# A change to a kernel

A Trainium2 kernel in raw Bass. Each change is traced through the code before it is run; then its result is given, and at the end why.

## The inputs

From the reference program:

~~~python
kernel_name = 'mk_gps_d1_gnn_r8_2e20fa'
~~~

The reference program's inputs, by name, type and shape:

~~~text
x: float32 [12500, 256]
src: int32 [212500]
dst: int32 [212500]
edge_weight: float32 [212500]
L0_gnn_W1: float32 [256, 256]
L0_gnn_b1: float32 [256]
L0_gnn_W2: float32 [256, 256]
L0_gnn_b2: float32 [256]
L0_gnn_eps: float32 [1]
L0_mix_w_qkv: float32 [768, 256, 5]
L0_mix_bn_gamma: float32 [768]
L0_mix_bn_beta: float32 [768]
L0_mix_w_dw: float32 [768, 1, 5]
L0_mix_w_pw: float32 [768, 32, 1]
L0_mix_w_res: float32 [256, 512, 1]
L0_mix_b_res: float32 [256]
L0_ffn_attention_mask: float32 [8, 1, 1, 512]
L0_ffn_wr: float32 [256, 1]
L0_ffn_br: float32 [1]
L0_ffn_w1: float32 [256, 1024]
L0_ffn_b1: float32 [1024]
L0_ffn_w2: float32 [1024, 256]
L0_ffn_b2: float32 [256]
~~~

## The kernel

This version passes the check below. Parts that the changes do not touch are left out, as marked.

~~~python
from contextlib import ExitStack
import numpy as np
import concourse.bass as bass
from concourse import mybir
ALU = mybir.AluOpType
ACT = mybir.ActivationFunctionType
F32 = mybir.dt.float32
I32 = mybir.dt.int32
AX_X = mybir.AxisListType.X
P = 128
D = 256
C = 2
QC = 6
HID = 1024
HC = HID // P
RING = 12
G = 7
LN_EPS = 1e-5
TINY = 1e-18
BALL = float(np.float32(1.0 - 1e-5))
AMAX = float(np.arctanh(np.float64(np.float32(1.0 - 1e-5))))
ATT_EPS = 1e-15
BIG = 1.0e6
LOWEST = -3.0e38
class Link:
    def __init__(self, eng, sem, per, i):
        self.eng, self.sem, self.per, self.n, self.i = eng, sem, per, 0, i
    def __call__(self, ins):
        self.n += 1
        ins.then_inc(self.sem, 1)
        self.eng.wait_ge(self.sem, self.i * self.per + self.n)
    def close(self):
        assert self.n == self.per, (self.n, self.per)
def build(nc, a, out):
    x, src, dst, ew = a["x"], a["src"], a["dst"], a["edge_weight"]
    N, E = x.shape[0], src.shape[0]
    NT = -(-N // P)
    NS = NT // 2
    LAST = N - (NT - 1) * P
    ET = -(-E // P)
    EC = -(-ET // P)
    FULL, TAIL = E // P, E % P
    SLOTS = -(-E // (NT * P)) + 1
    STEP_SLOTS = 2 * SLOTS
    TURNS = STEP_SLOTS // RING
    TW = EC * P + SLOTS
    TOP = N // 2 - 1
    QT = -(-TOP // P)
    QW = QT + (QT % 2)
    assert NT % (2 * G) == 0 and STEP_SLOTS % RING == 0 and TAIL
    with ExitStack() as ctx:
        def sb(name, shape, dt=F32):
            return ctx.enter_context(nc.sbuf_tensor(name, shape, dt))
        def psum(name, shape, dt=F32):
            return ctx.enter_context(nc.psum_tensor(name, shape, dt))
        def sem(name):
            return ctx.enter_context(nc.semaphore(name))
        def dram(name, shape, dt=F32):
            return nc.dram_tensor(name, shape, dt, kind="Internal").ap()
# ... lines 60 to 64 left out
        h0T = resident[:, :].rearrange("p (c n) -> p c n", c=C)
# ... lines 66 to 95 left out
        h0_sums = sb("h0_sums", [P, C, NT])
        route_w = sb("route_w", [P, NT])
        work = sb("work", [P, 10688])
        def view(base, at, *shape):
            n = 1
            for s in shape:
                n *= s
            v = base[:, at:at + n]
            if len(shape) == 2:
                v = v.rearrange("p (a b) -> p a b", b=shape[1])
            if len(shape) == 3:
                v = v.rearrange("p (a b c) -> p a b c", b=shape[1], c=shape[2])
            return v
# ... lines 109 to 153 left out
            def load(dst_ap, src_ap):
                act.dma_start(dst_ap, src_ap).then_inc(params_landed, 16)
# ... lines 156 to 190 left out
        N_CONST = 9
        def counted(eng, s, reg, by=1):
            eng.wait_ge(s, eng.snap(reg, min_val=1, max_val=1 << 20))
            eng.reg_add(reg, reg, by)
# ... lines 195 to 230 left out
        def tables_tensor(pe):
            pe.wait_ge(consts_ready, N_CONST)
            pe.wait_ge(ends_ready, 1)
            for k in range(2):
                nc.tensor.transpose(banks[k][0:EC, 0:P], ends[:, k, :], ident[:, :]).then_inc(ends_turned, 1)
            for k in range(3 * EC):
                if k < 2:
                    pe.wait_ge(ends_out, k + 1)
                if k >= 3:
                    pe.wait_ge(table_col, k - 2)
                nc.tensor.transpose(banks[k % 3][:, 0:P], rows[:, k // EC, k % EC, :], ident[:, :]
                                    ).then_inc(row_turned, 1)
        xb = [view(work, 1792 * h, G, D) for h in range(2)]
        hb = [view(work, 3584 + 1792 * h, G, D) for h in range(2)]
        st = [view(work, 7168 + 200 * h, 200) for h in range(2)]
        x_landed = [sem(f"x_landed{h}") for h in range(2)]
        xlast_clear, s0_ready = sem("xlast_clear"), sem("s0_ready")
        xn_ready, xn_stored = sem("xn_ready"), [sem(f"xn_stored{h}") for h in range(2)]
        ln_in, ln_out, h0_ready = sem("ln_in"), sem("ln_out"), sem("h0_ready")
        h0_turned, h0T_ready, gram_used = sem("h0_turned"), sem("h0T_ready"), sem("gram_used")
        gram_done = sem("gram_done")
        norm_link = sem("norm_link")
        NG = NT // G
        qkv_flat = qkv[:, :, :, :, :].rearrange("p a b c d -> p a (b c d)")
        turn_bank = [banks[0][:, 0:D], banks[1][:, 0:D], banks[2][:, 0:D], banks[3][:, 0:D],
                     qkv_flat[:, 0, 0:D], qkv_flat[:, 1, 0:D], qkv_flat[:, 2, 0:D]]
        gram = banks[4]
        NORM_LINKS = 9
        var_ready, rsqrt_seed = sem("var_ready"), sem("rsqrt_seed")
        act_norm_link = sem("act_norm_link")
        def norm_cols(h):
            pair = [view(st[h], 56 + 16 * q, 2, 8)[:, :, 0:G] for q in range(3)]
            return pair + [st[h][:, 104 + 8 * q:104 + 8 * q + G] for q in range(4)]
        def newton(v, link, y, x_, t):
            link(v.tensor_tensor(t, y, y, ALU.mult))
            link(v.scalar_tensor_tensor(t, t, -0.5, x_, ALU.mult, ALU.mult))
            link(v.scalar_tensor_tensor(y, t, 1.5, y, ALU.add, ALU.mult))
        def node_rows(t, first, n):
            if isinstance(first, int):
                r = t[first * P:(first + n) * P, :]
            else:
                r = t[bass.ds(first * P, n * P), :]
            return r.rearrange("(t p) d -> p t d", p=P)
        def norm_sync(sp):
            def load(g, h):
                sp.dma_start(xb[h], node_rows(x, g * G, G)).then_inc(x_landed[h], 16)
            def store(g, h):
                sp.wait_ge(xn_ready, g + 1)
                sp.dma_start(node_rows(xn_dram, g * G, G), xb[h]).then_inc(xn_stored[h], 16)
            load(0, 0)
            load(1, 1)
            with sp.Fori(0, NG // 2 - 2) as u:
                for h in range(2):
                    store(u * 2 + h, h)
                sp.wait_ge(h0_ready, u * (2 * G) + 2 * G)
                for h in range(2):
                    sp.wait_ge(xn_stored[h], u * 16 + 16)
                    load(u * 2 + (h + 2), h)
            for h in range(2):
                store(NG - 4 + h, h)
            sp.wait_ge(xn_stored[0], 16 * (NG // 2 - 1))
            sp.wait_ge(h0_ready, (NG - 3) * G)
            load(NG - 2, 0)
            sp.wait_ge(xn_stored[1], 16 * (NG // 2 - 1))
            sp.wait_ge(h0_ready, (NG - 2) * G)
            sp.dma_start(xb[1][:, 0:G - 1], node_rows(x, (NG - 1) * G, G - 1)).then_inc(x_landed[1], 16)
            sp.wait_ge(xlast_clear, 1)
            sp.dma_start(xb[1][0:LAST, G - 1], x[(NT - 1) * P:N, :]).then_inc(x_landed[1], 16)
            store(NG - 2, 0)
            store(NG - 1, 1)
        stats_ready = sem("stats_ready")
        def norm_vector(dve, stats_turn):
            v = nc.vector
            def step(g, h, landed):
                link = Link(dve, norm_link, NORM_LINKS, g)
                stats = view(st[h], 0, G, 6)
                mv = view(st[h], 42, G, 2)
                var, y, t, num, den, ln, s0 = norm_cols(h)
                dve.wait_ge(x_landed[h], landed)
                for k in range(G - 1):
                    v.bn_stats(stats[:, k], xb[h][:, k])
                v.bn_stats(stats[:, G - 1], xb[h][:, G - 1]).then_inc(stats_ready, 1)
                counted(dve, stats_ready, stats_turn)
                for k in range(G - 1):
                    v.bn_aggr(mv[:, k], stats[:, k])
                link(v.bn_aggr(mv[:, G - 1], stats[:, G - 1]))
                v.tensor_scalar(var[:, 0], mv[:, :, 1], LN_EPS, None, ALU.add)
                v.tensor_scalar(var[:, 1], mv[:, :, 1], TINY, None, ALU.add).then_inc(var_ready, 1)
                dve.wait_ge(rsqrt_seed, g + 1)
                newton(v, link, y, var, t)
                for k in range(G):
                    ins = v.tensor_scalar(xb[h][:, k], xb[h][:, k], mv[:, k, 0:1], y[:, 0, k:k + 1],
                                          ALU.subtract, ALU.mult)
                ins.then_inc(xn_ready, 1)
                v.tensor_tensor(t[:, 0], var[:, 1], y[:, 1], ALU.mult)
                link(v.tensor_tensor(t[:, 1], var[:, 0], y[:, 0], ALU.mult))
                v.scalar_tensor_tensor(num, t[:, 0], float(D) ** 0.5, y[:, 0], ALU.mult, ALU.mult)
                link(v.scalar_tensor_tensor(s0, t[:, 1], float(D) ** -0.5, y[:, 1], ALU.mult, ALU.mult))
                link(v.tensor_scalar(num, num, 1e-15, BALL, ALU.max, ALU.min))
                link(v.tensor_scalar(den, num, -1.0, 1.0, ALU.mult, ALU.add))
                link(v.reciprocal(den, den))
                v.scalar_tensor_tensor(num, num, 1.0, den, ALU.add, ALU.mult).then_inc(ln_in, 1)
                dve.wait_ge(ln_out, g + 1)
                v.scalar_tensor_tensor(s0, ln, 0.5, s0, ALU.mult, ALU.mult).then_inc(s0_ready, 1)
                link.close()
            with dve.Fori(0, NG // 2 - 1) as u:
                step(u * 2, 0, u * 16 + 16)
                step(u * 2 + 1, 1, u * 16 + 16)
            dve.wait_ge(xn_stored[1], 16 * (NG // 2 - 1))
            dve.wait_ge(h0_ready, (NG - 2) * G)
            v.memset(xb[1][:, G - 1], 0.0).then_inc(xlast_clear, 1)
            step(NG - 2, 0, 16 * (NG // 2))
            step(NG - 1, 1, 16 * (NG // 2 + 1))
        def norm_scalar(act):
            turned = act.alloc_register("turned")
            act.reg_mov(turned, 1)
            with act.Fori(0, NG // 2) as u:
                for h in range(2):
                    g = u * 2 + h
                    var, y, t, num, den, ln, s0 = norm_cols(h)
                    link = Link(act, act_norm_link, 1, g)
                    act.wait_ge(var_ready, g + 1)
                    link(nc.scalar.activation(t, var, ACT.Ln))
                    nc.scalar.activation(y, t, ACT.Exp, scale=-0.5).then_inc(rsqrt_seed, 1)
                    link.close()
                    act.wait_ge(ln_in, g + 1)
                    nc.scalar.activation(ln, num, ACT.Ln).then_inc(ln_out, 1)
                    act.wait_ge(s0_ready, g + 1)
                    act.wait_ge(gram_used, u * (2 * G) + h * G)
                    for k in range(G):
                        nc.scalar.activation(hb[h][:, k], xb[h][:, k], ACT.Copy, scale=s0[:, k:k + 1]
                                             ).then_inc(h0_ready, 1)
                    for k in range(G):
                        counted(act, h0_turned, turned)
                        t = g * G + k
                        for c in range(C):
                            ins = nc.scalar.activation(h0T[:, c, bass.ds(t * P, P)], turn_bank[k][:, c * P:(c + 1) * P],
                                                       ACT.Copy, accum_out=h0_sums[:, c, bass.ds(t, 1)])
                        ins.then_inc(h0T_ready, 1)
        def norm_tensor(pe):
            for b in range(4):
                nc.tensor.matmul(gram[:, b * P:(b + 1) * P], zeros[:, :], zeros[:, :], start=(b == 0), stop=False,
                                 skip_group_check=True)
            def step(g, h, first):
                for k in range(G):
                    pe.wait_ge(h0_ready, g * G + (k + 1))
                    if not first:
                        pe.wait_ge(h0T_ready, g * G + (k + 1 - G))
                    for c in range(C):
                        ins = nc.tensor.transpose(turn_bank[k][:, c * P:(c + 1) * P], hb[h][:, k, c * P:(c + 1) * P],
                                                  ident[:, :])
                    ins.then_inc(h0_turned, 1)
                    for c in range(C):
                        ins = nc.tensor.matmul(gram[:, c * D:(c + 1) * D], hb[h][:, k, c * P:(c + 1) * P], hb[h][:, k],
                                               start=False, stop=False, skip_group_check=True)
                    ins.then_inc(gram_used, 1)
            step(0, 0, True)
            step(1, 1, False)
            with pe.Fori(1, NG // 2) as u:
                step(u * 2, 0, False)
                step(u * 2 + 1, 1, False)
            nc.tensor.matmul(gram[:, 0:P], zeros[:, :], zeros[:, :], start=False, stop=True,
                             skip_group_check=True).then_inc(gram_done, 1)
# ... lines 394 to 400 left out
        def bn_scalar(act):
            link = Link(act, act_bn_link, 1, 0)
            act.wait_ge(bn_var_ready, 1)
            link(nc.scalar.activation(bn_t[:, 40:46], bn_t[:, 16:22], ACT.Ln))
            nc.scalar.activation(bn_y, bn_t[:, 40:46], ACT.Exp, scale=-0.5).then_inc(bn_seed, 1)
        act_bn_link = sem("act_bn_link")
        gw_banks = [[banks[0][:, :], banks[1][:, 0:D]], [banks[2][:, :], banks[3][:, 0:D]]]
        def bn_vector(dve):
# ... lines 409 to 411 left out
            for h in range(2):
                dve.wait_ge(xn_stored[h], 16 * (NG // 2))
            dve.wait_ge(h0T_ready, NT)
            dve.wait_ge(gram_used, NT)
            link(v.tensor_reduce(mean, h0_sums[:, :, :], AX_X, ALU.add))
            v.tensor_scalar(mean, mean, 1.0 / N, None, ALU.mult)
# ... lines 418 to 441 left out
        def bn_tensor(pe):
            pe.wait_ge(gram_read, 1)
            pe.wait_ge(params_landed, 16 * n_params)
            pe.wait_ge(h0T_ready, NT)
            for c in range(C):
                for part, (o, n) in enumerate(((0, 512), (512, 256))):
# ... lines 448 to 514 left out
        mix_link, tail_link = sem("mix_link"), sem("tail_link")
        def after(eng, s, v):
            if not (isinstance(v, int) and v <= 0):
                eng.wait_ge(s, v)
        def row_range(t, first, n):
            return t[bass.ds(first, n), :] if not isinstance(first, int) else t[first:first + n, :]
        def remainder(eng, t, body):
            lo = eng.value_load(bounds[0:1, bass.ds(t * 3 + 1, 1)], min_val=0, max_val=ET + SLOTS)
            hi = eng.value_load(bounds[0:1, bass.ds(t * 3 + 2, 1)], min_val=0, max_val=ET)
            with eng.If(lo < hi):
                with eng.Fori(lo, hi) as m:
                    body(m)
        def main_sync(sp):
            def load_xn(i, h):
                after(sp, sup_ready, i * 2 + (h - 1))
                sp.dma_start(xnin[h], row_range(xn_dram, i * (2 * P) + h * P, P)).then_inc(xnin_landed[h], 16)
            def load_x(j, h, n=P):
                after(sp, out_ready, j * 2)
                sp.dma_start(xin[h][:n], row_range(x, j * (2 * P) + h * P, n)).then_inc(xin_landed[h], 16)
            def store(j, h, n=P):
                sp.wait_ge(out_ready, j * 2 + (h + 1))
                sp.dma_start(row_range(pair_dram, j * (2 * P) + h * P, P), pair[h].rearrange("p a d -> p (a d)")
                             ).then_inc(pair_stored[h], 16)
                sp.dma_start(row_range(out, j * (2 * P) + h * P, n), pair[h][:n, 0]).then_inc(base_stored[h], 16)
            sp.wait_ge(bn_ready, 1)
            load_xn(0, 0)
            load_xn(0, 1)
            with sp.Fori(1, NS) as i:
                load_xn(i, 0)
                load_x(i - 1, 0)
                load_xn(i, 1)
                load_x(i - 1, 1)
                store(i - 1, 0)
                store(i - 1, 1)
            load_x(NS - 1, 0)
            load_x(NS - 1, 1, LAST)
            store(NS - 1, 0)
            store(NS - 1, 1, LAST)
        def main_pool(pool):
            pool.wait_ge(table_col, 3 * EC)
            pool.wait_ge(bounds_landed, 16)
            for h in range(2):
                pool.wait_ge(xn_stored[h], 16 * (NG // 2))
            turn, rem = pool.alloc_register("turn_p"), pool.alloc_register("rem_p")
            stage = pool.alloc_register("stage_p")
            pool.reg_mov(stage, 1)
            pool.reg_mov(turn, 1)
            pool.reg_mov(rem, 1)
            def rem_body(m):
                counted(pool, rem_ready, rem)
                nc.gpsimd.indirect_dma_start(out=rem_msg[:, :], out_offset=None, in_=xn_dram[:, :],
                                             in_offset=bass.IndirectOffsetOnAxis(ap=rem_src[:, :], axis=0)
                                             ).then_inc(rem_landed, 16)
            with pool.Fori(0, NS) as i:
                for h in range(2):
                    counted(pool, staged, stage)
                    for k in range(SLOTS):
                        q = (h * SLOTS + k) % RING
                        counted(pool, slot_used, turn)
                        nc.gpsimd.indirect_dma_start(
                            out=msg[q][:, :], out_offset=None, in_=xn_dram[:, :],
                            in_offset=bass.IndirectOffsetOnAxis(ap=src_stage[h][:, k:k + 1], axis=0)
                        ).then_inc(msg_landed[q], 16)
                    remainder(pool, i * 2 + h, rem_body)
        def main_scalar(act):
            s = nc.scalar
            def mix_norms(i, h):
                act.wait_ge(s2_done, i * 2 + (h + 1))
                after(act, om_ready, i * 2 + h)
                s.activation(sq_ts[0], qkv[:, :, :, 0, :].rearrange("p r i c -> p (r i) c"),
                             ACT.Square, accum_out=nsq[h][:, 0:1])
                s.activation(sq_ts[1], qkv[:, :, :, 1, :].rearrange("p r i c -> p (r i) c"),
                             ACT.Square, accum_out=nsq[h][:, 1:2])
                s.activation(rk, qkv[:, 1].rearrange("p i s c -> p (i s c)"), ACT.Relu).then_inc(nsq_ready, 1)
            def mix_s_seed(i, h, link):
                act.wait_ge(tot_ready, i * 2 + (h + 1))
                link(s.activation(s_t[h], nsq[h], ACT.Ln))
                s.activation(s_y[h], s_t[h], ACT.Exp, scale=-0.5).then_inc(s_seed, 1)
            def mix_v(i, h):
                act.wait_ge(s_ready, i * 2 + (h + 1))
                s.activation(vs, qkv[:, 2].rearrange("p i s c -> p (i s c)"), ACT.Identity, scale=s_col[h],
                             bias=att_eps_col).then_inc(vs_ready, 1)
            def mix_n3(i, h, link):
                act.wait_ge(om_ready, i * 2 + (h + 1))
                link(s.activation(sq_om, om, ACT.Square, accum_out=n3sq[h]))
                link(s.activation(n3_t[h], n3sq[h], ACT.Ln, bias=tiny_col))
                s.activation(n3_y[h], n3_t[h], ACT.Exp, scale=-0.5).then_inc(n3_ready, 1)
            def mix_outT(i, h):
                act.wait_ge(om_turned, i * 2 + (h + 1))
                after(act, ft_done, i * 2 + h)
                s.activation(outT.rearrange("p c n -> p (c n)"), banks[2 if h == 0 else 1][:, :], ACT.Copy
                             ).then_inc(outT_ready, 1)
            def mix_n4(i, h):
                act.wait_ge(ft_read, i * 2 + (h + 1))
                return s.activation(sq_ft[h], ft[h], ACT.Square, accum_out=n4sq[:, h:h + 1])
            def mix_n4_seed(i, link):
                link(mix_n4(i, 1))
                link(s.activation(n4_t, n4sq, ACT.Ln, bias=tiny_col))
                s.activation(n4_y, n4_t, ACT.Exp, scale=-0.5).then_inc(n4_ready, 1)
            def mix_exp(i):
                act.wait_ge(n4c_ready, i + 1)
                s.activation(e4, n4, ACT.Exp, scale=-2.0).then_inc(th_ready, 1)
            def tail_var_seed(j, link):
                act.wait_ge(var2_ready, j + 1)
                link(s.activation(tail_t, tail_var, ACT.Ln))
                s.activation(tail_y, tail_t, ACT.Exp, scale=-0.5).then_inc(var2_seed, 1)
            def tail_supT(j, h):
                act.wait_ge(sup_turned, j * 2 + (h + 1))
                after(act, w1_done, j)
                s.activation(supT[:, :, h * P:(h + 1) * P], banks[h][:, 0:D].rearrange("p (c n) -> p c n", c=C),
                             ACT.Copy).then_inc(supT_ready, 1)
            def tail_g1(j):
                act.wait_ge(w1_done, j + 1)
                after(act, w2_done, j * 2)
                for c in range(C):
                    ins = s.activation(gT[:, c], banks[2][:, c * D:(c + 1) * D], ACT.Relu, bias=b1_col[:, c:c + 1])
                ins.then_inc(g1_ready, 1)
            def step(i, j):
                mix = Link(act, act_mix_link, 8, i)
                tail = Link(act, act_tail_link, 1, j)
                after(act, s2_done, i * 2)
                for q in range(3):
                    act.wait_ge(h1_done, i * 3 + (q + 1))
                    for e in range(2):
                        k = 2 * q + e
                        ins = s.activation(h2T[:, k], banks[q][:, e * D:(e + 1) * D], ACT.Relu,
                                           scale=bn_a[:, k:k + 1], bias=bn_b[:, k:k + 1])
                    ins.then_inc(h2_ready, 1)
                if j is not None:
                    tail_supT(j, 0)
                    tail_supT(j, 1)
                mix_norms(i, 0)
                if j is not None:
                    tail_g1(j)
                mix_s_seed(i, 0, mix)
                mix_v(i, 0)
                mix_n3(i, 0, mix)
                if j is not None:
                    tail_var_seed(j, tail)
                mix_norms(i, 1)
                mix_outT(i, 0)
                mix_s_seed(i, 1, mix)
                mix_v(i, 1)
                mix_n3(i, 1, mix)
                mix_n4(i, 0)
                mix_outT(i, 1)
                mix_n4_seed(i, mix)
                mix_exp(i)
                mix.close()
            act.wait_ge(bn_ready, 1)
            step(0, None)
            with act.Fori(1, NS) as i:
                step(i, i - 1)
            tail_supT(NS - 1, 0)
            tail_supT(NS - 1, 1)
            tail_g1(NS - 1)
            tail_var_seed(NS - 1, Link(act, act_tail_link, 1, NS - 1))
        MIX_LINKS, TAIL_LINKS = 31, 13
        def main_vector(dve, stats_turn):
            v = nc.vector
            rem = dve.alloc_register("rem_v")
            dve.reg_mov(rem, 1)
            def one_hot(dst_ap, h, m):
                return v.tensor_scalar(dst_ap, iota_t[h][:, :], dstT[:, bass.ds(m, 1)], ewT[:, bass.ds(m, 1)],
                                       ALU.is_equal, ALU.mult)
            def start_tile(i, h):
                t = i * 2 + h
                lo = dve.value_load(bounds[0:1, bass.ds(t * 3, 1)], min_val=0, max_val=ET)
                after(dve, slot_used, i * STEP_SLOTS + h * SLOTS)
                v.tensor_scalar(iota_t[h][:, :], iota[:, :], tile_col[:, bass.ds(t, 1)], None, ALU.add
                                ).then_inc(iota_ready, 1)
                v.tensor_scalar(src_stage[h][:, :], srcT[:, bass.ds(lo, SLOTS)], 0.0, None, ALU.add
                                ).then_inc(staged, 1)
                return lo
            def edge(i, k, lo):
                dve.wait_ge(slot_used, i * STEP_SLOTS + (k + 1))
                if k % SLOTS == 0:
                    dve.wait_ge(iota_ready, i * 2 + (k // SLOTS + 1))
                one_hot(sel[k % RING][:, :], k // SLOTS, lo + k % SLOTS).then_inc(sel_ready, 1)
            def rem_edges(i, h):
                def body(m):
                    dve.wait_ge(rem_used, dve.snap(rem, min_val=1, max_val=1 << 20))
                    v.tensor_scalar(rem_src[:, :], srcT[:, bass.ds(m, 1)], 0.0, None, ALU.add)
                    one_hot(rem_sel[:, :], h, m).then_inc(rem_ready, 1)
                    dve.reg_add(rem, rem, 1)
                remainder(dve, i * 2 + h, body)
            def mix_norms(i, h, link):
                dve.wait_ge(nsq_ready, i * 2 + (h + 1))
                v.tensor_reduce(sumk[h], rk.rearrange("p (g d) -> p g d", d=32), AX_X, ALU.add)
                link(v.scalar_tensor_tensor(nsq[h][:, 1:2], nsq[h][:, 0:1], TINY, nsq[h][:, 1:2], ALU.add, ALU.add))
                v.tensor_scalar(nsq[h][:, 0:1], nsq[h][:, 0:1], TINY, None, ALU.add).then_inc(tot_ready, 1)
            def mix_scale(i, h, link):
                dve.wait_ge(s_seed, i * 2 + (h + 1))
                newton(v, link, s_y[h], nsq[h], s_t[h])
                link(v.tensor_scalar(s_y[h], s_y[h], AMAX, 1.0, ALU.mult, ALU.min))
                v.tensor_tensor(s_col[h], s_y[h][:, 0:1], s_y[h][:, 1:2], ALU.min).then_inc(s_ready, 1)
# ... lines 711 to 723 left out
            def mix_c(i, h, link):
                dve.wait_ge(n3_ready, i * 2 + (h + 1))
                newton(v, link, n3_y[h], n3sq[h], n3_t[h])
                link(v.tensor_tensor(n3_t[h], s_col[h], s_col[h], ALU.mult))
                link(v.scalar_tensor_tensor(c_col[h], n3_y[h], AMAX, n3_t[h], ALU.mult, ALU.min))
            def mix_ft(i, h):
                dve.wait_ge(ft_done, i * 2 + (h + 1))
                v.scalar_tensor_tensor(ft[h], banks[0 if h == 0 else 2][:, 0:D], c_col[h], bres_row[:, :],
                                       ALU.mult, ALU.add).then_inc(ft_read, 1)
            def mix_n4(i, link):
                dve.wait_ge(n4_ready, i + 1)
                newton(v, link, n4_y, n4sq, n4_t)
                v.tensor_tensor(n4, n4sq, n4_y, ALU.mult).then_inc(n4c_ready, 1)
            def mix_f(i, link):
                dve.wait_ge(th_ready, i + 1)
                link(v.tensor_scalar(n4_t, e4, 1.0, None, ALU.add))
                v.tensor_scalar(e4, e4, -1.0, 1.0, ALU.mult, ALU.add)
                link(v.reciprocal(n4_t, n4_t))
                link(v.tensor_tensor(e4, e4, n4_t, ALU.mult))
                link(v.scalar_tensor_tensor(f4, e4, BALL, n4_y, ALU.min, ALU.mult))
            def take_sup(i, h):
                dve.wait_ge(agg_done, i * 2 + (h + 1))
                dve.wait_ge(xnin_landed[h], i * 16 + 16)
                after(dve, sup_turned, i * 2 + (h - 1))
                v.scalar_tensor_tensor(sup[h], xnin[h], eps1_col, agg[h][:, 0:D], ALU.mult, ALU.add
                                       ).then_inc(sup_ready, 1)
            def combine(j, h, link):
# ... lines 751 to 755 left out
                link(v.scalar_tensor_tensor(x2b[h], ft[h], f_col[h], u_row, ALU.mult, ALU.add))
                v.bn_stats(tail_stats[h], x2b[h]).then_inc(stats_ready, 1)
                if isinstance(j, int):
                    dve.wait_ge(stats_ready, NG + 2 * j + h + 1)
                else:
                    counted(dve, stats_ready, stats_turn)
                link(v.bn_aggr(tail_mv[:, h], tail_stats[h]))
            def tail_variance(j):
                v.tensor_scalar(tail_var, tail_mv[:, :, 1], LN_EPS, None, ALU.add).then_inc(var2_ready, 1)
            def tail_rstd(j, link):
                dve.wait_ge(var2_seed, j + 1)
                newton(v, link, tail_y, tail_var, tail_t)
            def tail_out(j, h, link):
                after(dve, pair_stored[h], j * 16)
                after(dve, base_stored[h], j * 16)
                link(v.tensor_scalar(pair[h][:, 1], x2b[h], tail_mv[:, h, 0:1], tail_y[:, h:h + 1], ALU.subtract, ALU.mult))
                v.tensor_tensor_reduce(u_row, pair[h][:, 1], wr_row[:, :], 1.0, 0.0, ALU.mult, ALU.add, tail_acc[:, h:h + 1])
                link(v.tensor_tensor(pair[h][:, 0], x2b[h], pair[h][:, 1], ALU.add))
                v.tensor_scalar(route_w[:, bass.ds(j * 2 + h, 1)], tail_acc[:, h:h + 1], br_col, None, ALU.add
                                ).then_inc(out_ready, 1)
            def step(i, j):
                mix = Link(dve, mix_link, MIX_LINKS, i)
                tail = Link(dve, tail_link, TAIL_LINKS, j)
                for k in range(STEP_SLOTS):
                    if k % SLOTS == 0:
                        lo = start_tile(i, k // SLOTS)
                    edge(i, k, lo)
                    if k % SLOTS == SLOTS - 1:
                        rem_edges(i, k // SLOTS)
                    if j is not None:
                        if k == 1:
                            take_sup(j, 1)
                        if k == 14:
                            combine(j, 0, tail)
                        if k == 15:
                            combine(j, 1, tail)
                            tail_variance(j)
                        if k == 17:
                            tail_rstd(j, tail)
                            tail_out(j, 0, tail)
                            tail_out(j, 1, tail)
                            tail.close()
                    for h, at in ((0, 8), (1, 16)):
                        if k == at:
                            mix_norms(i, h, mix)
                        if k == at + 2:
                            mix_scale(i, h, mix)
                        if k == at + 4:
                            mix_out(i, h, mix)
                        if k == at + 7:
                            mix_c(i, h, mix)
                    if k == 21:
                        take_sup(i, 0)
                    if k == 22:
                        mix_ft(i, 0)
                    if k == 28:
                        mix_ft(i, 1)
                    if k == 31:
                        mix_n4(i, mix)
                    if k == 33:
                        mix_f(i, mix)
                mix.close()
            step(0, None)
            with dve.Fori(1, NS) as i:
                step(i, i - 1)
            take_sup(NS - 1, 1)
            tail = Link(dve, tail_link, TAIL_LINKS, NS - 1)
            combine(NS - 1, 0, tail)
            combine(NS - 1, 1, tail)
            tail_variance(NS - 1)
            tail_rstd(NS - 1, tail)
            tail_out(NS - 1, 0, tail)
            tail_out(NS - 1, 1, tail)
            tail.close()
        def main_tensor(pe):
            te = nc.tensor
            rem = pe.alloc_register("rem_t")
            pe.reg_mov(rem, 1)
            def edge(i, k):
                h, q = k // SLOTS, k % RING
                if k % SLOTS == 0:
                    after(pe, sup_ready, i * 2 + (h - 1))
                pe.wait_ge(sel_ready, i * STEP_SLOTS + (k + 1))
                pe.wait_ge(msg_landed[q], i * (16 * TURNS) + 16 * (k // RING + 1))
                te.matmul(agg[h][:, 0:D], sel[q][:, :], msg[q][:, :], start=(k % SLOTS == 0), stop=False,
                          skip_group_check=True).then_inc(slot_used, 1)
            def end_tile(i, h):
                def body(m):
                    r = pe.snap(rem, min_val=1, max_val=1 << 20)
                    pe.wait_ge(rem_ready, r)
                    pe.wait_ge(rem_landed, r * 16)
                    te.matmul(agg[h][:, 0:D], rem_sel[:, :], rem_msg[:, :], start=False, stop=False,
                              skip_group_check=True).then_inc(rem_used, 1)
                    pe.reg_add(rem, rem, 1)
                remainder(pe, i * 2 + h, body)
                te.matmul(agg[h][:, 0:1], zeros[:, :], zeros[:, 0:1], start=False, stop=True,
                          skip_group_check=True).then_inc(agg_done, 1)
            def mix_h1(i, q):
                after(pe, ft_read if q != 1 else outT_ready, i * 2 - (1 if q == 0 else 0))
                for e in range(2):
                    k = 2 * q + e
                    for c in range(C):
                        ins = te.matmul(banks[q][:, e * D:(e + 1) * D], wqkvT[:, c, k * P:(k + 1) * P],
                                        h0T[:, c, bass.ds(i * (2 * P), 2 * P)], start=(c == 0), stop=(c == C - 1))
                ins.then_inc(h1_done, 1)
            def mix_qkv(i, h):
                pe.wait_ge(h2_ready, i * 3 + 3)
                after(pe, v_read, i * 2 + h)
                for k in range(QC):
                    lhs = h2T[:, k, h * P:(h + 1) * P]
                    te.transpose(qkv[:, k // 2, k % 2, 0, :], lhs, ident[:, :])
                    ins = te.matmul(qkv[:, k // 2, k % 2, 1, :], lhs, mixW[:, k, :], start=True, stop=True)
                ins.then_inc(s2_done, 1)
            def mix_outT(i, j, h):
                pe.wait_ge(om_ready, i * 2 + (h + 1))
                if h == 0 and j is not None:
                    pe.wait_ge(g1_ready, j + 1)
                if h == 1 and j is not None:
                    pe.wait_ge(w2_read, j * 2 + 2)
                for c in range(4):
                    ins = te.transpose(banks[2 if h == 0 else 1][:, c * P:(c + 1) * P], om[:, c * P:(c + 1) * P],
                                       ident[:, :])
                ins.then_inc(om_turned, 1)
            def mix_ft(i, j, h):
                pe.wait_ge(outT_ready, i * 2 + (h + 1))
                if h == 0 and j is not None:
                    pe.wait_ge(w2_read, j * 2 + 1)
                for c in range(4):
                    ins = te.matmul(banks[0 if h == 0 else 2][:, 0:D], outT[:, c], wresT[:, c],
                                    start=(c == 0), stop=(c == 3))
                ins.then_inc(ft_done, 1)
            def tail_supT(j, h):
                pe.wait_ge(sup_ready, j * 2 + (h + 1))
                if isinstance(j, int) and j == NS - 1:
                    pe.wait_ge(ft_read, 2 * NS)
                    pe.wait_ge(outT_ready, 2 * NS)
                else:
                    pe.wait_ge(h2_ready, j * 3 + (4 + h))
                for c in range(C):
                    ins = te.transpose(banks[h][:, c * P:(c + 1) * P], sup[h][:, c * P:(c + 1) * P], ident[:, :])
                ins.then_inc(sup_turned, 1)
            def tail_w1(j):
                pe.wait_ge(supT_ready, j * 2 + 2)
                if not (isinstance(j, int) and j == NS - 1):
                    pe.wait_ge(h2_ready, j * 3 + 6)
                for m in range(C):
                    for c in range(C):
                        ins = te.matmul(banks[2][:, m * D:(m + 1) * D], w1T[:, c, m * P:(m + 1) * P], supT[:, c],
                                        start=(c == 0), stop=(c == C - 1))
                ins.then_inc(w1_done, 1)
            def tail_w2(j, h):
                pe.wait_ge(g1_ready, j + 1)
                for c in range(C):
                    ins = te.matmul(banks[h][:, 0:D], gT[:, c, h * P:(h + 1) * P], w2T[:, c],
                                    start=(c == 0), stop=(c == C - 1))
                ins.then_inc(w2_done, 1)
            def step(i, j):
                for k in range(STEP_SLOTS):
                    edge(i, k)
                    if k % SLOTS == SLOTS - 1:
                        end_tile(i, k // SLOTS)
                    if k < 3:
                        mix_h1(i, k)
                    if j is not None:
                        if k in (3, 4):
                            tail_supT(j, k - 3)
                        if k == 8:
                            tail_w1(j)
                        if k in (11, 12):
                            tail_w2(j, k - 11)
                    if k == 6:
                        mix_qkv(i, 0)
                    if k == 14:
                        mix_qkv(i, 1)
                    if k == 16:
                        mix_outT(i, j, 0)
                    if k == 19:
                        mix_ft(i, j, 0)
                    if k == 23:
                        mix_outT(i, j, 1)
                    if k == 26:
                        mix_ft(i, j, 1)
            pe.wait_ge(bn_ready, 1)
            te.matmul(agg[0][:, 0:1], zeros[:, :], zeros[:, 0:1], start=True, stop=True).then_inc(slot_used, RING)
            te.matmul(agg[0][:, 0:1], zeros[:, :], zeros[:, 0:1], start=True, stop=True).then_inc(rem_used, 1)
            step(0, None)
            with pe.Fori(1, NS) as i:
                step(i, i - 1)
            tail_supT(NS - 1, 0)
            tail_supT(NS - 1, 1)
            tail_w1(NS - 1)
            tail_w2(NS - 1, 0)
            tail_w2(NS - 1, 1)
        BITS = 31
        at = lambda n, w: resident[:, n:n + w]
        wm, vv, flag, gt, eq, pre, incl, selm = (at(100 * q, NT) for q in range(8))
        rank_i, r_i, q_i = (at(800 + 100 * q, NT).bitcast(I32) for q in range(3))
        r_f, q_f, tok = (at(1100 + 100 * q, NT) for q in range(3))
        bits = at(1400, BITS).bitcast(I32)
        bits_f = at(1460, BITS)
        col = [at(1440 + q, 1) for q in range(12)]
        cnt, cge, sgn, kcol, thresh, need, part = col[:7]
        m_i, cand_i, inc_i = (c.bitcast(I32) for c in col[7:10])
        p_col = col[10]
        hot_r = [at(1500 + 128 * q, P) for q in range(2)]
# ... lines 961 to 968 left out
        def only_nodes(pool, dst_ap, src_ap):
            return nc.gpsimd.affine_select(out=dst_ap, in_=src_ap, compare_op=ALU.is_ge, fill=LOWEST, base=N - 1,
                                           pattern=[[-P, NT]], channel_multiplier=-1)
        def route_pool(pool):
            pool.wait_ge(h1_done, 3 * NS)
            for b in range(BITS):
                nc.gpsimd.memset(bits[:, b:b + 1], 1 << (BITS - 1 - b))
            nc.gpsimd.iota(p_col, [[0, 1]], base=0, channel_multiplier=1, allow_small_or_imprecise_dtypes=True
                           ).then_inc(route_consts, 1)
            pool.wait_ge(out_ready, 2 * NS)
            only_nodes(pool, wm, route_w[:, :]).then_inc(wm_ready, 1)
            pool.wait_ge(v_scaled, 1)
            only_nodes(pool, vv, vv).then_inc(vv_ready, 1)
        def ranks(v, link, counts):
            link(v.tensor_copy(pre, counts[:, 0:NT]))
            link(v.tensor_tensor_scan(incl, ones[:, 0:NT], counts[:, P:P + NT], 0.0, ALU.mult, ALU.add))
            link(v.tensor_tensor(pre, pre, incl, ALU.add))
            link(v.tensor_tensor(pre, pre, counts[:, P:P + NT], ALU.subtract))
        def route_vector(dve):
# ... lines 988 to 1028 left out
            with dve.Fori(0, NS) as i:
                for h in range(2):
                    dve.wait_ge(hot_used, i * 2 + (h + 1))
                    v.tensor_scalar(hot_r[h], iota[:, :], r_f[:, bass.ds(i * 2 + h, 1)], None, ALU.is_equal)
                    v.tensor_scalar(hot_q[h], iota[:, 0:QW], q_f[:, bass.ds(i * 2 + h, 1)],
                                    tok[:, bass.ds(i * 2 + h, 1)], ALU.is_equal, ALU.mult).then_inc(hot_ready, 1)
            dve.wait_ge(ids_done, 1)
            v.tensor_copy(ids, banks[3][:, 0:QW]).then_inc(ids_ready, 1)
# ... lines 1037 to 1062 left out
        GN = QW // 2
        ROWS_LAST = TOP - (QT - 1) * P
# ... lines 1065 to 1086 left out
        N_FFN_PARAMS = 4
        def ffn_load(act):
            act.wait_ge(h1_done, 3 * NS)
            for d, s_ in ((fw1, a["ffn_w1"].rearrange("(c p) h -> p c h", p=P)),
                          (fw2, a["ffn_w2"].rearrange("(c p) d -> p c d", p=P)),
                          (fb2_row, a["ffn_b2"].partition_broadcast(P)), (fb1, a["ffn_b1"])):
                act.dma_start(d, s_).then_inc(ffn_params, 16)
        def ffn_pool(pool):
# ... lines 1095 to 1097 left out
            def gather(g, f):
                if isinstance(g, int):
                    pool.wait_ge(ids_staged, g + 1)
                else:
                    counted(pool, ids_staged, stage)
                for j in range(2):
                    nc.gpsimd.indirect_dma_start(
                        out=pairs[f][j].rearrange("p a d -> p (a d)"), out_offset=None, in_=pair_dram[:, :],
                        in_offset=bass.IndirectOffsetOnAxis(ap=id_stage[f][:, j:j + 1], axis=0)
                    ).then_inc(pair_landed[f], 16)
            def scatter(g, f, tiles=2, n=P):
                if isinstance(g, int):
                    pool.wait_ge(y_ready, g + 1)
                else:
                    counted(pool, y_ready, done)
                for j in range(tiles):
                    nc.gpsimd.indirect_dma_start(
                        out=out[:, :], out_offset=bass.IndirectOffsetOnAxis(ap=id_stage[f][:n, j:j + 1], axis=0),
                        in_=o_row[f][j][:n], in_offset=None).then_inc(scattered[f], 16)
# ... lines 1117 to 1120 left out
            gather(1, 1)
            pool.reg_mov(stage, 3)
            with pool.Fori(0, (GN - 3) // 2) as u:
                for f in range(2):
                    scatter(u * 2 + f, f)
                    gather(u * 2 + f, f)
            scatter(GN - 3, 0)
            gather(GN - 1, 0)
            scatter(GN - 2, 1)
            scatter(GN - 1, 0, tiles=1, n=ROWS_LAST)
            pool.wait_ge(scattered[0], 32 * (GN // 2) + 16)
            pool.wait_ge(scattered[1], 32 * (GN // 2))
        def ffn_scalar(act):
            s = nc.scalar
            def turned(g, f):
                act.wait_ge(x_turned, g + 1)
                after(act, hid_done, g * 4 - 4)
                s.activation(xT[f].rearrange("p c n -> p (c n)"), banks[0][:, :], ACT.Copy).then_inc(xT_ready, 1)
            def hidden(g):
                after(act, y_done, g)
                for q in range(4):
                    act.wait_ge(hid_done, g * 4 + (q + 1))
                    for e in range(2):
                        k = 2 * q + e
                        ins = s.activation(hT[:, k], hid_banks[q][:, e * D:(e + 1) * D], ACT.Gelu_apprx_tanh,
                                           bias=fb1[:, k:k + 1])
                    ins.then_inc(hid_read, 1)
            act.wait_ge(ffn_params, 16 * N_FFN_PARAMS)
            turned(0, 0)
            with act.Fori(0, GN // 2) as u:
                for f in range(2):
                    hidden(u * 2 + f)
                    turned(u * 2 + (f + 1), 1 - f)
            hidden(GN - 1)
        def ffn_vector(dve):
            v = nc.vector
            def stage(g, f):
                if not (isinstance(g, int) and g < 2):
                    dve.wait_ge(scattered[f], g * 16 - 16 * f)
                v.tensor_copy(id_stage[f], ids[:, bass.ds(g * 2, 2)]).then_inc(ids_staged, 1)
            def weigh(g, f):
                dve.wait_ge(pair_landed[f], g * 16 + (32 - 16 * f))
                link = Link(dve, w_link, 2, g)
                for j in range(2):
                    link(v.tensor_tensor_reduce(w_dump, pairs[f][j][:, 1], wr_row[:, :], 1.0, 0.0, ALU.mult, ALU.add,
                                                w_sel[f][:, j:j + 1]))
                v.tensor_scalar(w_sel[f], w_sel[f], br_col, None, ALU.add).then_inc(w_ready, 1)
            def result(g, f):
                dve.wait_ge(y_done, g + 1)
                dve.wait_ge(w_ready, g + 1)
                for j in range(2):
                    ins = v.tensor_tensor(y_row[f][j], y_bank[:, j * D:(j + 1) * D], fb2_row, ALU.add)
                ins.then_inc(y_read, 1)
                dve.wait_ge(y_read, g + 1)
                for j in range(2):
                    ins = v.scalar_tensor_tensor(o_row[f][j], y_row[f][j], w_sel[f][:, j:j + 1], pairs[f][j][:, 0],
                                                 ALU.mult, ALU.add)
                ins.then_inc(y_ready, 1)
# ... lines 1179 to 1181 left out
            weigh(0, 0)
            with dve.Fori(0, (GN - 3) // 2) as u:
                for f in range(2):
                    g = u * 2 + f
# ... lines 1186 to 1195 left out
        def ffn_tensor(pe):
            te = nc.tensor
            def turn(g, f):
                pe.wait_ge(pair_landed[f], g * 16 + (32 - 16 * f))
                after(pe, xT_ready, g)
                for c in range(C):
                    for j in range(2):
                        ins = te.transpose(banks[0][:, (c * 2 + j) * P:(c * 2 + j + 1) * P],
                                           pairs[f][j][:, 1, c * P:(c + 1) * P], ident[:, :])
                ins.then_inc(x_turned, 1)
            def hidden(g, f):
                pe.wait_ge(xT_ready, g + 1)
                for q in range(4):
                    after(pe, hid_read, g * 4 + (q - 3))
                    for e in range(2):
                        k = 2 * q + e
                        for c in range(C):
                            ins = te.matmul(hid_banks[q][:, e * D:(e + 1) * D], fw1[:, c, k * P:(k + 1) * P], xT[f][:, c],
                                            start=(c == 0), stop=(c == C - 1))
                    ins.then_inc(hid_done, 1)
            def project(g):
                pe.wait_ge(hid_read, g * 4 + 4)
                after(pe, y_read, g)
                for j in range(2):
                    for k in range(HC):
                        ins = te.matmul(y_bank[:, j * D:(j + 1) * D], hT[:, k, j * P:(j + 1) * P], fw2[:, k],
                                        start=(k == 0), stop=(k == HC - 1))
                ins.then_inc(y_done, 1)
# ... lines 1224 to 1239 left out
        def _(sp):
            tables_sync(sp)
            norm_sync(sp)
            main_sync(sp)
        @block.gpsimd
        def _(pool):
            tables_pool(pool)
            main_pool(pool)
            route_pool(pool)
            ffn_pool(pool)
        @block.scalar
        def _(act):
            params_act(act)
            norm_scalar(act)
            bn_scalar(act)
            main_scalar(act)
            ffn_load(act)
            ffn_scalar(act)
        @block.vector
        def _(dve):
            tables_vector(dve)
            stats_turn = dve.alloc_register("stats_turn")
            dve.reg_mov(stats_turn, 1)
            norm_vector(dve, stats_turn)
            bn_vector(dve)
            main_vector(dve, stats_turn)
            route_vector(dve)
            ffn_vector(dve)
        @block.tensor
        def _(pe):
            tables_tensor(pe)
            norm_tensor(pe)
            bn_tensor(pe)
            main_tensor(pe)
            route_tensor(pe)
            ffn_tensor(pe)
def kernel(**inputs):
    import concourse.bacc as bacc
    from concourse.bass_utils import run_bass_kernel_spmd
    A = {k: np.ascontiguousarray(v) for k, v in inputs.items()}
    def roles(w, axis):
        s = w.shape
        w = w.reshape(s[:axis] + (8, 3, 32) + s[axis + 1:])
        return np.swapaxes(w, axis, axis + 1).reshape(s)
# ... lines 1284 to 1302 left out
    for name, arr in laid.items():
        arr = np.ascontiguousarray(arr)
        arrays["in_" + name] = arr
        args[name] = nc.dram_tensor("in_" + name, arr.shape, mybir.dt.from_np(arr.dtype), kind="ExternalInput").ap()
    out = nc.dram_tensor("out", A["x"].shape, F32, kind="ExternalOutput").ap()
# ... lines 1308 to 1311 left out
~~~

## The check

Each version is built for the chip and then run in the instruction-level simulator with its race detector on. The run must end, and the outputs must be finite and agree with the reference within bounds. A version can fail by a data race, a semaphore race, a deadlock, NaN or inf, wrong values, a read of memory that it has not written, or a refusal by the build. The simulator fills memory that was never written with NaN and refuses most reads of bytes that still belong to an earlier tile.

## Change 1, to the kernel above

~~~diff
--- before.py
+++ after.py
@@ -344,29 +344,33 @@
         def norm_scalar(act):
             turned = act.alloc_register("turned")
             act.reg_mov(turned, 1)
-            with act.Fori(0, NG // 2) as u:
+            def step(g, h, used):
+                var, y, t, num, den, ln, s0 = norm_cols(h)
+                link = Link(act, act_norm_link, 1, g)
+                act.wait_ge(var_ready, g + 1)
+                link(nc.scalar.activation(t, var, ACT.Ln))
+                nc.scalar.activation(y, t, ACT.Exp, scale=-0.5).then_inc(rsqrt_seed, 1)
+                link.close()
+                act.wait_ge(ln_in, g + 1)
+                nc.scalar.activation(ln, num, ACT.Ln).then_inc(ln_out, 1)
+                act.wait_ge(s0_ready, g + 1)
+                if used is not None:
+                    act.wait_ge(gram_used, used)
+                for k in range(G):
+                    nc.scalar.activation(hb[h][:, k], xb[h][:, k], ACT.Copy, scale=s0[:, k:k + 1]
+                                         ).then_inc(h0_ready, 1)
+                for k in range(G):
+                    counted(act, h0_turned, turned)
+                    for c in range(C):
+                        ins = nc.scalar.activation(h0T[:, c, bass.ds((g * G + k) * P, P)],
+                                                   turn_bank[k][:, c * P:(c + 1) * P],
+                                                   ACT.Copy, accum_out=h0_sums[:, c, bass.ds(g * G + k, 1)])
+                    ins.then_inc(h0T_ready, 1)
+            step(0, 0, None)
+            step(1, 1, None)
+            with act.Fori(1, NG // 2) as u:
                 for h in range(2):
-                    g = u * 2 + h
-                    var, y, t, num, den, ln, s0 = norm_cols(h)
-                    link = Link(act, act_norm_link, 1, g)
-                    act.wait_ge(var_ready, g + 1)
-                    link(nc.scalar.activation(t, var, ACT.Ln))
-                    nc.scalar.activation(y, t, ACT.Exp, scale=-0.5).then_inc(rsqrt_seed, 1)
-                    link.close()
-                    act.wait_ge(ln_in, g + 1)
-                    nc.scalar.activation(ln, num, ACT.Ln).then_inc(ln_out, 1)
-                    act.wait_ge(s0_ready, g + 1)
-                    act.wait_ge(gram_used, u * (2 * G) + h * G)
-                    for k in range(G):
-                        nc.scalar.activation(hb[h][:, k], xb[h][:, k], ACT.Copy, scale=s0[:, k:k + 1]
-                                             ).then_inc(h0_ready, 1)
-                    for k in range(G):
-                        counted(act, h0_turned, turned)
-                        t = g * G + k
-                        for c in range(C):
-                            ins = nc.scalar.activation(h0T[:, c, bass.ds(t * P, P)], turn_bank[k][:, c * P:(c + 1) * P],
-                                                       ACT.Copy, accum_out=h0_sums[:, c, bass.ds(t, 1)])
-                        ins.then_inc(h0T_ready, 1)
+                    step(u * 2 + h, h, u * (2 * G) + (h - 1) * G)
         def norm_tensor(pe):
             for b in range(4):
                 nc.tensor.matmul(gram[:, b * P:(b + 1) * P], zeros[:, :], zeros[:, :], start=(b == 0), stop=False,
@@ -539,13 +543,16 @@
             sp.wait_ge(bn_ready, 1)
             load_xn(0, 0)
             load_xn(0, 1)
-            with sp.Fori(1, NS) as i:
+            def step(i):
                 load_xn(i, 0)
                 load_x(i - 1, 0)
                 load_xn(i, 1)
                 load_x(i - 1, 1)
                 store(i - 1, 0)
                 store(i - 1, 1)
+            step(1)
+            with sp.Fori(2, NS) as i:
+                step(i)
             load_x(NS - 1, 0)
             load_x(NS - 1, 1, LAST)
             store(NS - 1, 0)
@@ -663,7 +670,8 @@
                 mix.close()
             act.wait_ge(bn_ready, 1)
             step(0, None)
-            with act.Fori(1, NS) as i:
+            step(1, 0)
+            with act.Fori(2, NS) as i:
                 step(i, i - 1)
             tail_supT(NS - 1, 0)
             tail_supT(NS - 1, 1)
@@ -816,7 +824,8 @@
                         mix_f(i, mix)
                 mix.close()
             step(0, None)
-            with dve.Fori(1, NS) as i:
+            step(1, 0)
+            with dve.Fori(2, NS) as i:
                 step(i, i - 1)
             take_sup(NS - 1, 1)
             tail = Link(dve, tail_link, TAIL_LINKS, NS - 1)
@@ -939,7 +948,8 @@
             te.matmul(agg[0][:, 0:1], zeros[:, :], zeros[:, 0:1], start=True, stop=True).then_inc(slot_used, RING)
             te.matmul(agg[0][:, 0:1], zeros[:, :], zeros[:, 0:1], start=True, stop=True).then_inc(rem_used, 1)
             step(0, None)
-            with pe.Fori(1, NS) as i:
+            step(1, 0)
+            with pe.Fori(2, NS) as i:
                 step(i, i - 1)
             tail_supT(NS - 1, 0)
             tail_supT(NS - 1, 1)
@@ -1147,7 +1157,10 @@
                     ins.then_inc(hid_read, 1)
             act.wait_ge(ffn_params, 16 * N_FFN_PARAMS)
             turned(0, 0)
-            with act.Fori(0, GN // 2) as u:
+            for g in range(2):
+                hidden(g)
+                turned(g + 1, 1 - g)
+            with act.Fori(1, GN // 2) as u:
                 for f in range(2):
                     hidden(u * 2 + f)
                     turned(u * 2 + (f + 1), 1 - f)
~~~

### Trace

1. The hunks, in the diff's order.
- `norm_scalar`: the loop body becomes `step(g, h, used)`. Groups 0 and 1 are peeled without a `gram_used` wait, and the loop waits for `u * (2 * G) + (h - 1) * G`. Touches `hb`, `st`, `h0T`, `h0_sums`, `turn_bank`.
- `main_sync`: trip 1 is peeled as `step(1)`, loop from 2. Touches `xnin`, `xin`, `pair`.
- `main_scalar`: `step(1, 0)` is peeled, loop from 2.
- `main_vector`: `step(1, 0)` is peeled, loop from 2. `combine`, `tail_out` and others now get the plain integer `j = 0`.
- `main_tensor`: `step(1, 0)` is peeled, loop from 2.
- `ffn_scalar`: g = 0, 1 are peeled, loop from u = 1.

2. `norm_scalar`: does the lower `gram_used` threshold still protect `hb`? G = 7. Group 2 (u = 1, h = 0) now waits for 14 - 7 = 7 where it waited for 14. It writes `hb[0]`, last read by group 0. PE increments `gram_used` after the k-th gram matmul, and the matching transposes are issued earlier. The Trainium skill's TensorE page says matmuls start and complete in program order, so 7 means all of group 0's reads are over. Group 3 (h = 1) waits for 14, which covers group 1's reads of `hb[1]`. A middle trip u = 3, h = 0 waits for 35 = 5 groups, and group 6 reuses group 4's buffer: exact. The last trip has the same form.

3. Groups 0 and 1 wait for nothing on `gram_used`. Could `hb[1]`, inside `work`, still be in use by the tables phase? Group 0 on ScalarE already ran `counted(act, h0_turned, turned)` seven times, and PE reaches those increments only after `tables_tensor`. `act.wait_ge(s0_ready, g + 1)` brings VectorE past `tables_vector`, whose body is left out. Group 0's old wait was for 0, so it closed nothing. The old value 7 for group 1 guarded no earlier reader of `hb[1]` in this phase. Evacuation remains guarded by `counted` on `h0_turned`, seven per group, the register running 1, 2, ... through peel and loop alike: the register is advanced in both.

4. `main_sync`, i = 1: `load_xn(1, 0)` waits `sup_ready` 1, `load_xn(1, 1)` waits 2. `load_x(0, h)` has `out_ready` 0, skipped by `after`, equal to a wait for 0. `store(0, h)` waits `out_ready` 1 and 2. Loop i = 2 continues with `sup_ready` 3, 4 and `out_ready` 2. Integer slices cover the same rows. Closed.

5. `main_scalar`, `step(1, 0)`: `Link(act, act_mix_link, 8, 1)` waits for 8 + n, and `Link(act, act_tail_link, 1, 0)` for n. `after(act, w1_done, 0)` and `after(act, w2_done, 0)` are skipped, which are first uses. The loop then has i = 2, j = 1 with thresholds in terms of i and j only. No register carries a count here, so nothing is lost by peeling.

6. `main_tensor`, `step(1, 0)`: in `tail_supT` the branch `isinstance(j, int) and j == NS - 1` is false for j = 0, so `h2_ready` 4 and 5 are awaited as before. `tail_w1(0)` awaits 6. `rem` is advanced inside `end_tile`'s body whatever the type of i. `slot_used`, `sel_ready` and `msg_landed` thresholds are formulas in i. Closed.

7. `main_vector`: which counts here live in registers? `rem` advances in `rem_edges` for any i. `stats_turn` is used in `combine`:
`if isinstance(j, int): dve.wait_ge(stats_ready, NG + 2 * j + h + 1)`
`else: counted(dve, stats_ready, stats_turn)`.
The value entering this phase: `norm_vector` runs 2·(NG//2 - 1) + 2 = NG steps, each with one `stats_ready` increment and one `counted`. So the semaphore is NG and the register is NG + 1.

8. Before the change the first tail was j = i - 1 in the loop, not an int. It used `counted`: h = 0 waited NG + 1, h = 1 waited NG + 2, and the register grew by 2 per trip. Only j = NS - 1 outside the loop took the integer branch, where the register no longer mattered.

9. After the change j = 0 is an int. It waits NG + 1 and NG + 2 by constants, which are right, but `eng.reg_add(reg, reg, by)` does not run. The register stays at NG + 1 while the semaphore reaches NG + 2.

10. The loop's first trip, i = 2, j = 1, h = 0: `bn_stats(tail_stats[0], x2b[0])` will raise the semaphore from NG + 2 to NG + 3. `counted` waits for NG + 1, already met. The next instruction is `bn_aggr(tail_mv[:, 0], tail_stats[0])`, reading what that `bn_stats` writes. For h = 1 the wait is NG + 2 where NG + 4 is needed. In a middle trip j = 5, h = 0, the wait is NG + 9 where NG + 11 is needed, with NG + 10 already reached. Every loop trip is late by two.

11. Does anything else order the pair? The `link` before `bn_stats` waits for `x2b[h]`, before the write. The `link` around `bn_aggr` waits after the read. Nothing stands between them but the stale wait. Does queue order suffice on one engine? The Trainium skill's VectorE page says the DRAIN does not make a same-engine read-after-write safe, and that stale reads were measured without a semaphore. So write and read of `tail_stats[h]` are unordered. Lines 751 to 755 of `combine` precede `bn_stats` and cannot stand between.

12. Is it rather a semaphore race? All increments of `stats_ready` come from VectorE in one sequence, and the wait is satisfied before the new one. What is broken is ordering of memory. It cannot hang either, as the threshold is too low.

13. `ffn_scalar`: peeled `hidden(0)`, `turned(1, 1)`, `hidden(1)`, `turned(2, 0)`. The old u = 0 gave the same buffers. `after` thresholds: `hid_done` 0 and 4, `y_done` 0 and 1. Loop u = 1 starts at `hidden(2)`, `turned(3, 1)`. Closed.

14. Forecast: the other hunks hold by their counts. The peeled `step(1, 0)` on VectorE leaves `stats_turn` two behind, so from j = 1 on `bn_aggr` reads `tail_stats[h]` unordered with `bn_stats`. This is on every schedule, and the race detector should report it first. Values might also go wrong, but later than the race.

Verdict before the run: it fails with a data race (chance of passing: 4 in 100).

### Result

The version failed with a data race.

~~~text
RaceCondition: Single-core race (core 0)
READ(work) without proper synchronization with prior op WRITE(work) which is DVE instruction #809, but this READ is only synchronized with DVE instructions through #808.
Prior Instruction I-3697 : DVE BNStats wait:S[tail_link]>=R[DVE_tmp_3694] out=[dt.float32@work_set+9376:[[10688, 128], [1, 6]]] in=[dt.float32@work_set+7424:[[10688, 128], [1, 256]]]  update:S[stats_ready]++1
Current Instruction I-3702 : DVE BNStatsAggregate out=[dt.float32@work_set+9360:[[10688, 128], [1, 2]]] in=[dt.float32@work_set+9376:[[10688, 128], [1, 6]]]  update:S[tail_link]++1
Prior Instruction Traceback:
  File
~~~

## Trying a fix

Steps 9 to 11 found this. I-3697, DVE #809, writes `tail_stats[h]` at work+9376; I-3702 reads it, ordered only through #808. Its traceback is cut. The integer branch of `combine` does not advance `stats_turn`; calling `counted` for every j does.

~~~diff
--- before.py
+++ after.py
@@ -764,8 +764,5 @@
                 link(v.scalar_tensor_tensor(x2b[h], ft[h], f_col[h], u_row, ALU.mult, ALU.add))
                 v.bn_stats(tail_stats[h], x2b[h]).then_inc(stats_ready, 1)
-                if isinstance(j, int):
-                    dve.wait_ge(stats_ready, NG + 2 * j + h + 1)
-                else:
-                    counted(dve, stats_ready, stats_turn)
+                counted(dve, stats_ready, stats_turn)
                 link(v.bn_aggr(tail_mv[:, h], tail_stats[h]))
             def tail_variance(j):
~~~

The register enters at NG + 1 and grows once per `bn_stats`, so tail j, half h waits for NG + 2j + h + 1, in the peeled step, the loop and the last tail alike. The peel stays. No semaphore, link count or buffer changes. The remaining risk is a later fault that the race hid, in the main loop or `ffn_scalar`; their printed thresholds match the old ones, so a pass is likely. Chance of passing: 93 in 100.

The patched version passed the check.

The pass confirms that `combine` is ordered with the change's peeled steps kept; it proves no hunk alone, and the patched version was not run on a chip. The patch cures the fault: each `bn_aggr` again waits for its own `bn_stats`. It gives up no overlap, since in the last tail the register equals the former constant. Advancing `stats_turn` inside the integer branch would be another place to mend.

## Why change 1 failed

A wait whose threshold lives in a register and that is meant for the newest increment is right only if the register has kept step with the semaphore: every raise of the semaphore run before that wait must be accounted for in the register, by counting it or by setting the register. The need for that wait comes from the message and the skill's VectorE page. Before the change, every tail ahead of the last had a loop index for `j`, so `counted` kept `stats_turn` in step. A chip would be exposed to stale statistics; this exact pair was not run on silicon.

The trace in hindsight. The trace reached the real cause. Steps 9 and 10 decided it, and step 11 excluded queue order; their counts hold. The `gram_used` values 7, 14 and 35 and the `sup_ready` values 1 to 4 also hold.

Step 6 is loose on `slot_used`: `main_tensor` does not wait on it. VectorE waits by a formula in i, and Pool waits by the register `turn`, in a loop that is not peeled.

Step 14 says too much with "from j = 1 on". The last tail, j = NS - 1, takes the integer branch, whose constant is right, so its pair was ordered. The late waits are those of the loop's tails, j = 1 to NS - 2.

Step 3 leaned on the left-out `tables_vector` for any earlier use of `work`. The patched version keeps all the peeled steps, so its pass settles for the simulator the doubts closed in steps 2 to 6 and 13.

To carry over. When a loop trip is peeled so that its index becomes a plain integer, check every branch on the type of the index, here `isinstance(j, int)`, for a register count that the integer branch skips, and compare the register with the semaphore at the first remaining trip.
